# A change to a kernel

A Trainium2 kernel in raw Bass. Each change is traced through the code before it is run; then its result is given, and at the end why.

## The inputs

From the reference program:

~~~python
kernel_name = 'mk_gnn_preln_d2_gnn_r8_59b4fa'
~~~

The reference program's inputs, by name, type and shape:

~~~text
x: float32 [6250, 128]
src: int32 [106250]
dst: int32 [106250]
edge_type_16: int32 [106250]
L0_gnn_W1: float32 [128, 128]
L0_gnn_b1: float32 [128]
L0_gnn_W2: float32 [128, 128]
L0_gnn_b2: float32 [128]
L1_gnn_edge_emb_W: float32 [16, 32]
L1_gnn_msg_W: float32 [128, 160]
L1_gnn_msg_b: float32 [128]
L1_gnn_upd_W: float32 [128, 128]
L1_gnn_upd_b: float32 [128]
L1_gnn_ln_g: float32 [128]
L1_gnn_ln_b: float32 [128]
~~~

## The kernel

This version passes the check below. Parts that the changes do not touch are left out, as marked.

~~~python
import concourse.bass as bass
from concourse import mybir
from contextlib import ExitStack
from collections import namedtuple
P = 128
C = 8
GE = C * P
GROUPS_STEP = 4
STEPS_MAIN = 13
BLOCK_C = GROUPS_STEP * C
GROUPS = 2 * STEPS_MAIN * GROUPS_STEP
Early = namedtuple("Early", "start v blocks groups first")
def gnn_program(nc, N, x, src, dst, first_dst, etype_cols, etype, W1T, b1, W2T, b2, embT, msgWT, msg_b,
                updWT, upd_b, ln_g, ln_b, out):
    fp32 = mybir.dt.float32
    fp16 = mybir.dt.float16
# ... lines 17 to 20 left out
    AX = mybir.AxisListType
    F = x.shape[1]
    TILES = x.shape[0] // P
    SPILL = 3
    BUCKETS = TILES + SPILL
# ... lines 26 to 28 left out
    NB = (B + 4, B + 4, B)
    OFF = (0, NB[0], NB[0] + NB[1])
    SORTED = max(NB)
    EXTRA = SORTED - B
    FIRST = tuple(n * GROUPS_STEP for n in NB)
    NG = tuple(GROUPS - f for f in FIRST)
    GOFF = (0, NG[0], NG[0] + NG[1])
    FIRST_GROUP = B * GROUPS_STEP
    BLOCK_COLS = SORTED * BLOCK_C
    WIN_G, WIN_B = P, 2 * P
    WINDOWS = TILES + 1
    COLS = WINDOWS * P + P
    UNITS = []
    while sum(map(len, UNITS)) < BUCKETS:
        at = sum(map(len, UNITS))
# ... lines 44 to 49 stand in the diff
    SLOTS = 3
    DIGIT = 16
    assert WIN_B == DIGIT * DIGIT
    STEPS = TILES // STEP
# ... lines 54 to 56 left out
    NEAR_SLOTS, RING = 3, 6
    PAIR_UNITS = []
    while sum(map(len, PAIR_UNITS)) < BUCKETS:
        at = sum(map(len, PAIR_UNITS))
        PAIR_UNITS.append(range(at, at + (4 if len(PAIR_UNITS) < 4 else 3)))
    PAIR = 2 * U
    PAIRED = NB[1] // 2 * PAIR
# ... lines 64 to 67 left out
    with ctx:
        def sb(name, shape, dt=fp32):
            return ctx.enter_context(nc.sbuf_tensor(name, shape, dt))
        def sem(name):
            return ctx.enter_context(nc.semaphore(name))
# ... lines 73 to 78 left out
        h2_tab = nc.dram_tensor("h2_tab", (P, TILES, F), fp32, kind="Internal").ap()
        near_tab = nc.dram_tensor("near_tab", (NB[0], P, BUCKETS, WIN_B), bf16, kind="Internal").ap()
        count_tab = nc.dram_tensor("count_tab", (TILES, P), fp32, kind="Internal").ap()
        src_tab = nc.dram_tensor("src_tab", (B, BUCKETS, P), bf16, kind="Internal").ap()
        type_tab = nc.dram_tensor("type_tab", (B, BUCKETS, P), bf16, kind="Internal").ap()
# ... lines 84 to 86 left out
        dst_all = sb("dst_all", [P, GROUPS * C], i32)
        base_all = sb("base_all", [P, GROUPS], i32)
# ... lines 89 to 94 stand in the diff
        slot_dst = sb("slot_dst", [P, B * BUCKETS])
        slot_src2 = [sb(f"slot_src2{k}", [P, BUCKETS, 2], bf16) for k in range(2)]
        slot_dst2 = [sb(f"slot_dst2{k}", [P, BUCKETS, 2], bf16) for k in range(2)]
        rel_pairs = sb("rel_pairs", [P, GROUPS * C - PAIRS_FROM, 2], bf16)
        rel_last = sb("rel_last", [P, EXTRA * BLOCK_C])
        far_block = sb("far_block", [P, EXTRA * BLOCK_C])
        far_group = sb("far_group", [P, EXTRA * BLOCK_C])
# ... lines 102 to 149 left out
        cnt = x_or_cnt[:, :]
# ... lines 151 to 172 left out
            def take(shape, dt=fp32, size=4):
                a, at[0] = carve(region, at[0], shape, dt, size)
                return a
            return take
        region_a = sb("region_a", [P, 6300])
        take = carver(region_a)
        dst_hot = [take([P, J, WIN_B], bf16, 2) for _ in range(2)]
        dst_hot.append(src_in_all[:, :].rearrange("p (j f) -> p j f", f=WIN_B))
        near = [take([P, J, WIN_B], bf16, 2) for _ in range(NEAR_SLOTS)]
        BC = BLOCK_C
# ... lines 183 to 185 left out
        sort_small = take([P, 4, BC])
        split_codes = [take([P, 2 * BC, 2], fp16, 2) for _ in range(2)]
        slot_pairs = take([P, BC, 2], fp16, 2)
        rel_i = take([P, 3, BC], i32)
# ... lines 190 to 192 left out
        take = carver(region_a)
        near_in = [take([P, 2 * len(PAIR_UNITS[0]) * WIN_B], bf16, 2) for _ in range(RING)]
        take = carver(region_a)
        dst_hot_f = [take([P, J, WIN_B]) for _ in range(2)]
        messages = [take([P, J, F]) for _ in range(2)]
        take = carver(region_a)
        hslot = [take([P, n, F]) for _, n in HALVES]
        rslot = [take([P, n, F]) for _, n in HALVES]
        take = carver(region_a)
        wide = HALVES[0][1]
        h_u = [take([P, wide, F]) for _ in range(SLOTS)]
        r_u = [take([P, wide, F]) for _ in range(SLOTS)]
        o_u = [take([P, wide, F]) for _ in range(SLOTS)]
        take = carver(region_a)
        h_t, r_t, o_t = ([take([P, wide, F]) for _ in range(4)] for _ in range(3))
# ... lines 208 to 220 stand in the diff
        h_e = [take([P, wide, F]) for _ in range(2)]
        r_e = h_e
        h2_e = [take([P, wide, F]) for _ in range(2)]
        o_e = [take([P, wide, F]) for _ in range(2)]
        turned = [take([P, wide * P]) for _ in range(2)]
        parts_e = [take([P, wide, K3 * F], bf16, 2) for _ in range(2)]
        btypes_in = [take([P, J * P], bf16, 2) for _ in range(2)]
        take = carver(region_b)
        types_in = [take([P, GE], i32) for _ in range(2)]
        types_hot = [take([P, GE], bf16, 2) for _ in range(2)]
# ... lines 231 to 239 stand in the diff
        bsum_ps = [[banks[:, k, 0:WIN_B] for k in own] for own in ((1, 3), (1, 4), (1, 1))]
        pair_ps = [banks[:, k, 0:2 * WIN_B].rearrange("p (b f) -> p b f", f=WIN_B) for k in (1, 4)]
        spill_ps = [banks[:, k, 0:2 * WIN_B].rearrange("p (b f) -> p b f", f=WIN_B) for k in (5, 6)]
        bcnt_ps = banks[:, 2, 0:WIN_B]
        code_T_ps = banks[0:BUCKETS, 2, 256:512]
        digits_ps = banks[0:DIGIT, 2, 0:DIGIT]
        before_ps = banks[:, 2, 64:64 + TP]
        table_ps = banks[:, 2, 128:128 + 2 * BUCKETS]
# ... lines 248 to 265 left out
        consts = sem("consts")
        cleared = sem("cleared")
        dve_step = sem("dve_step")
# ... lines 269 to 294 left out
        near_stored = sems("near_stored", NEAR_SLOTS)
        near_loaded = sems("near_loaded", RING)
# ... lines 297 to 303 stand in the diff
        block_counted = sem("block_counted")
        coded_ready = sem("coded_ready")
# ... lines 306 to 363 left out
        again_stored = sem("again_stored")
        EDGE_LOADS = 4 * 16
# ... lines 366 to 372 stand in the diff
        FB_ALL = GROUPS * WINDOWS
        FB_ADDS = GROUPS * (3 * WINDOWS + 1)
# ... lines 375 to 383 left out
        class Steps:
            def __init__(self, eng):
                self.eng, self.base, self.n = eng, 0, 0
            def done(self, ins):
                ins.then_inc(dve_step, 1)
                self.n += 1
            def wait(self):
                self.eng.wait_ge(dve_step, self.base + self.n)
# ... lines 392 to 431 left out
        def early_units(layer):
            half = node_of(FIRST[layer])
# ... lines 434 to 510 left out
        def _(sp):
            sp.dma_start(src_all[:, :], src).then_inc(edges_in, 16)
            sp.dma_start(dst_all[:, :], dst).then_inc(edges_in, 16)
            sp.dma_start(base_all[:, :], first_dst.partition_broadcast(P)).then_inc(edges_in, 16)
            sp.dma_start(far[:, 0:BLOCK_COLS].bitcast(i32), etype_cols[:, 0:BLOCK_COLS]).then_inc(edges_in, 16)
# ... lines 516 to 522 left out
            sp.wait_ge(cleared, 4)
# ... lines 524 to 584 left out
            def load_unit(b, u):
                slots = len(UNITS[u]) * P
                for tab_, to in ((src_tab, src_in), (type_tab, btypes_in)):
                    sp.dma_start(to[u % 2][:, 0:slots],
                                 tab_[bass.ds(b, 1), UNITS[u][0]:UNITS[u][-1] + 1, :].rearrange("a t s -> a (t s)")
                                 .broadcast_to([P, slots])).then_inc(src_loaded[u % 2], 16)
# ... lines 591 to 714 left out
        def _(pool):
            def iota(to, pattern, base, mult):
                nc.gpsimd.iota(to, pattern, base=base, channel_multiplier=mult,
                               allow_small_or_imprecise_dtypes=True).then_inc(consts, 1)
# ... lines 719 to 723 left out
            iota(tile_row[:, :], [[1, TP]], 0, 0)
            iota(part_no[:, :], [[0, 1]], 0, 1)
            iota(part_i[:, 0:1], [[0, 1]], 0, 1)
            nc.gpsimd.memset(ones_b[:, :], 1.0).then_inc(consts, 1)
            nc.gpsimd.memset(eps[:, :], EPS).then_inc(consts, 1)
            nc.gpsimd.memset(ones[:, :], 1.0).then_inc(consts, 1)
            nc.gpsimd.memset(below[:, :], 1.0).then_inc(cleared, 1)
# ... lines 731 to 737 stand in the diff
                                    base=0, pattern=[[-1, P]], channel_multiplier=1).then_inc(consts, 1)
            nc.gpsimd.affine_select(out=below[:, :], in_=below[:, :], compare_op=ALU.is_gt, fill=0.0,
                                    base=0, pattern=[[1, P]], channel_multiplier=-1).then_inc(consts, 1)
# ... lines 741 to 744 left out
            def clear_sums(layer):
# ... lines 746 to 753 left out
                nc.gpsimd.memset(agg[:, TILES * P:], 0.0).then_inc(sums_cleared, 1)
# ... lines 755 to 764 left out
            def gather(layer, to, cols, done):
                for c in range(C):
                    nc.gpsimd.indirect_dma_start(
                        out=to[:, c, :], out_offset=None, in_=tab[layer],
                        in_offset=bass.IndirectOffsetOnAxis(ap=cols[:, c:c + 1], axis=0)).then_inc(done, 16)
# ... lines 770 to 785 left out
            for layer in range(LAYERS):
                to = rows_f if layer == 2 else rows
                for k in range(NG[layer]):
# ... lines 789 to 802 left out
                    if this.n == 1:
                        for h in range(2):
                            pool.wait_ge(h_ready[h], 2 * STEPS)
                        nc.gpsimd.memset(cnt, 0.0).then_inc(sums_cleared, 1)
# ... lines 807 to 825 left out
        def _(act):
# ... lines 827 to 837 left out
            def first_parts(i, h, layer, what, value):
                what.then_inc(h_ready[h], 1)
                act.wait_ge(h_ready[h], i * 2 + (layer * 2 * STEPS + 1))
                nc.scalar.activation(htab[:, tiles(i, h), part(0)], value[h], ACT.Copy).then_inc(h_ready[h], 1)
            x_tiles = lambda j, t: xres[:, t, :]
            def make_rows():
                act.wait_ge(code_T_stored, 32 * B)
                for v in range(NV + 1):
# ... lines 846 to 854 left out
                    if v > 0:
                        act.wait_ge(rows_scaled, v)
                        nc.scalar.activation(htab[:, in_unit(v - 1), part(0)], h_u[(v - 1) % SLOTS][:, 0:len(tiles_of(v - 1)), :],
                                             ACT.Copy).then_inc(first_part, 1)
# ... lines 859 to 874 left out
            def source_turned(i):
# ... lines 876 to 880 left out
                nc.scalar.activation(turned[i % 2][:, 0:n], ps[:, 0:n], ACT.Copy).then_inc(turn_read, 1)
            def source_products(i):
# ... lines 883 to 888 left out
                nc.scalar.activation(o_of(i)[:, 0:n, :], ps[:, 0:n, :], ACT.Copy).then_inc(y_read, 1)
# ... lines 890 to 892 left out
            def source_first(i):
# ... lines 894 to 897 left out
                nc.scalar.activation(parts_of(i)[:, :, part(0)], o_of(i)[:, 0:n, :], ACT.Copy).then_inc(first_part, 1)
            def source_second(i):
                n = len(tiles_of(ORDER[1][i]))
                act.wait_ge(rest_made, NV + i + 1)
                nc.scalar.activation(parts_of(i)[:, :, part(1)], r_of(i)[:, 0:n, :], ACT.Copy).then_inc(second_part, 1)
# ... lines 903 to 915 left out
            def sources_again():
                for i, e in enumerate(EARLY[1]):
# ... lines 918 to 925 left out
                    nc.scalar.activation(turned[0][:, 0:n * P], early_turn_ps[:, 0:n * P], ACT.Copy).then_inc(again, 1)
                    act.wait_ge(again, first + 16)
                    nc.scalar.activation(o_e[0][:, 0:n, :], early_y_ps[:, 0:n, :], ACT.Copy).then_inc(again, 1)
                    act.wait_ge(again, first + 17)
                    nc.scalar.activation(parts_e[0][:, 0:n, part(0)], o_e[0][:, 0:n, :], ACT.Copy).then_inc(again, 1)
                    act.wait_ge(again, first + 19)
                    nc.scalar.activation(parts_e[0][:, 0:n, part(1)], r_e[0][:, 0:n, :], ACT.Copy).then_inc(again, 1)
# ... lines 933 to 968 left out
            def tail_last():
                for s in range(NE[2], NV + 1):
                    if s < NV:
# ... lines 972 to 992 stand in the diff
                    act.wait_ge(unit_summed, n - NEAR_SLOTS + 1)
                    act.wait_ge(near_stored[slot], 16 * (n // NEAR_SLOTS))
                for h, (at, most) in enumerate(NEAR_HALVES):
                    own = min(most, m - at)
                    act.wait_ge(near_built, 2 * n + h + 1)
                    nc.scalar.activation(near[slot][:, at:at + own, :], near_ps[h][:, 0:own, :], ACT.Copy)\
                        .then_inc(near_made, 1)
            for layer in range(LAYERS):
                def step(b, first):
                    c = Count(act, layer, b, first)
# ... lines 1003 to 1010 stand in the diff
                            continue
                        early_last(b * U + u)
# ... lines 1013 to 1041 left out
        def _(pe):
# ... lines 1043 to 1054 left out
            def window_count(s):
                for c in range(C):
                    mm(cnt_ps[0], ones_b[:, :], hot_b[s][:, c, :], c == 0, c == C - 1)
# ... lines 1058 to 1061 left out
            def sort_before(n):
                pe.wait_ge(in_tile_ready, n)
# ... lines 1064 to 1071 left out
            def sort_turn(n):
                pe.wait_ge(consts, CONSTS)
# ... lines 1074 to 1085 left out
            def block_count(b):
# ... lines 1087 to 1089 left out
                mm(bcnt_ps, ones[0:DIGIT, :], spread.rearrange("p a b -> p (a b)")).then_inc(block_counted, 1)
            def row_tile(first, t):
                return t if t < TILES else bass.ds(first + (t - TILES), 1)
            def near_build(n, h):
                u, slot = n % U, n % 3
# ... lines 1095 to 1118 left out
            def pick(c, u, j):
                t, slots = UNITS[u][j], slice(j * P, (j + 1) * P)
                left = src_hot[u % 2][:, slots]
# ... lines 1122 to 1159 left out
            pe.wait_ge(consts, CONSTS)
# ... lines 1161 to 1167 left out
            for layer in range(LAYERS):
# ... lines 1169 to 1192 left out
                def loaded_unit(n, firsts):
# ... lines 1194 to 1197 left out
                    to, from_ = pair_ps[pair % 2], near_slot(n)
# ... lines 1199 to 1214 left out
                def step(b, first):
# ... lines 1216 to 1222 left out
                    for u in range(U):
# ... lines 1224 to 1264 left out
                        if layer == 2 and unit_at(k) is not None:
                            i, half = unit_at(k)
# ... lines 1267 to 1290 left out
                with pe.If(far_n > 0):
                    def fb_group(g, first):
# ... lines 1293 to 1295 left out
                        def fb_window(w, first):
                            if layer == 2:
                                pe.wait_ge(fb_msgs, g + 1)
                            else:
# ... lines 1300 to 1306 stand in the diff
                    if layer > 0:
                        for i, e in enumerate(EARLY[layer]):
# ... lines 1309 to 1342 left out
                for v in range(NV):
# ... lines 1344 to 1349 left out
                    if v == 1:
                        pe.wait_ge(count_rows_in, 32)
                        pe.wait_ge(rinv_ready, 1)
                        mm(degree_ps[:, SOON:], count_rows[:, :], ident[0:TILES, SOON:TILES]).then_inc(degree_done, 1)
        @block.vector
        def _(dve):
            steps = Steps(dve)
            V = nc.vector
            def chained(*instructions):
                for make in instructions:
                    steps.done(make())
                    steps.wait()
# ... lines 1362 to 1367 left out
            def mean_and_var():
                steps.wait()
# ... lines 1370 to 1372 left out
                steps.wait()
# ... lines 1374 to 1376 left out
                steps.wait()
                V.scalar_tensor_tensor(out=var[:, :], in0=var[:, :], scalar=1.0 / F, in1=std[:, :],
                                       op0=ALU.mult, op1=ALU.add).then_inc(stats_ready, 1)
            def make_norm(k):
                dve.wait_ge(std_ready, k + 1)
                chained(lambda: V.reciprocal(rstd[k][:, :], std[:, :]))
                V.scalar_tensor_tensor(out=nmr[k][:, :], in0=mean[:, :], scalar=-1.0, in1=rstd[k][:, :],
                                       op0=ALU.mult, op1=ALU.mult).then_inc(norm_ready, 1)
            def rests(i, layer, value, first=False):
                for h in range(2):
# ... lines 1387 to 1389 left out
                    V.tensor_tensor(rslot[h], value[h], htab[:, tiles(i, h), part(0)], ALU.subtract).then_inc(rest_h[h], 1)
# ... lines 1391 to 1406 left out
            int_a, int_b = (spare_rows[:, k * BLOCK_COLS:(k + 1) * BLOCK_COLS].bitcast(i32) for k in range(2))
            float_c = rows[1][:, :, :].rearrange("p c f -> p (c f)").bitcast(fp32)[:, 0:BLOCK_COLS]
            types_i = far[:, 0:BLOCK_COLS].bitcast(i32)
            block_src, block_rel = src_all[:, 0:BLOCK_COLS], rel[:, 0:BLOCK_COLS]
            extra = slice(B * BC, SORTED * BC)
            by_block = lambda a: a.rearrange("p (n c) -> p n c", c=BC)
            first_of_block = lambda a: a[:, FIRST_GROUP:FIRST_GROUP + EXTRA * GROUPS_STEP]\
                .rearrange("p (n g) -> p n g", g=GROUPS_STEP)[:, :, 0:1].broadcast_to([P, EXTRA, BC])
# ... lines 1415 to 1427 stand in the diff
                    chained(lambda: V.tensor_tensor(int_a, int_a, int_b, ALU.add),
                            lambda: V.tensor_copy(codes[:, 0, :], int_a))
                elif k == 2:
                    chained(lambda: V.tensor_tensor(per_group(rel), per_group(dst_all),
                                                    base_all[:, :].unsqueeze(2).broadcast_to([P, GROUPS, C]), ALU.subtract))
                elif k == 3:
                    chained(lambda: V.tensor_single_scalar(float_c, block_rel, 0.0, op=ALU.is_ge),
                            lambda: V.scalar_tensor_tensor(out=float_c, in0=block_rel, scalar=float(WIN_B - 1), in1=float_c,
                                                           op0=ALU.is_le, op1=ALU.mult))
                elif k == 4:
# ... lines 1438 to 1441 left out
                elif k == 5:
                    chained(lambda: V.tensor_tensor(by_block(float_c[:, 0:EXTRA * BC]), by_block(dst_all[:, extra]),
# ... lines 1444 to 1446 left out
                        lambda: V.scalar_tensor_tensor(out=float_c[:, 0:EXTRA * BC], in0=rel_last[:, :], scalar=float(WIN_B - 1),
                                                       in1=float_c[:, 0:EXTRA * BC], op0=ALU.is_le, op1=ALU.mult),
                        lambda: V.scalar_tensor_tensor(out=codes[:, 1, extra], in0=rel_last[:, :], scalar=1.0,
                                                       in1=float_c[:, 0:EXTRA * BC], op0=ALU.add, op1=ALU.mult))
                else:
                    V.tensor_copy(rel_pairs[:, :, :], rel[:, PAIRS_FROM:].unsqueeze(2)
                                  .broadcast_to([P, GROUPS * C - PAIRS_FROM, 2])).then_inc(edges_read, 1)
            twos = lambda a: a.rearrange("p i (k two) -> p i k two", two=2)
            def of_pairs(to, numbers, pairs, op):
                n, size = to.shape[1], to.shape[2]
                return V.tensor_tensor(twos(to), twos(numbers), pairs.unsqueeze(2).broadcast_to([P, n, size // 2, 2]), op)
            by_tile = lambda row: row.unsqueeze(1).broadcast_to([P, T, BC])
            every = lambda row, n: row[:, :].unsqueeze(1).broadcast_to([P, n, row.shape[1]])
            def sort_tiles(b):
# ... lines 1461 to 1502 stand in the diff
                                         .broadcast_to([P, 2 * BC, 2])))
            def make_digit_hot(b):
                if b > 0:
                    dve.wait_ge(digits_done, b)
                steps.wait()
                of_pairs(digit_hot, columns_b[:, 0:DIGIT].unsqueeze(1).broadcast_to([P, 2 * BC, DIGIT]), digit_pairs,
                         ALU.is_equal).then_inc(digit_hot_ready, 1)
            def make_spread(b):
                dve.wait_ge(digits_done, b + 1)
                if b > 0:
                    dve.wait_ge(block_counted, b)
                V.tensor_tensor(spread, digits_ps.unsqueeze(1).broadcast_to([DIGIT, DIGIT, DIGIT]), digit_mask[:, :, :], ALU.mult)\
# ... lines 1515 to 1531 stand in the diff
                    steps.done(V.scalar_tensor_tensor(out=slot_pairs, in0=pair(spill), scalar=float(-P), in1=pair(rank),
                                                      op0=ALU.mult, op1=ALU.add))
                    steps.wait()
                    own = dve.value_load(first_tile[0:1, bass.ds(b * GROUPS_STEP, 1)], min_val=0, max_val=TILES - SPILL)
# ... lines 1536 to 1542 stand in the diff
                for at in range(0, BC, C):
                    last = of_pairs(slot_hot[:, at:at + C, :], every(columns1_h, C), slot_pairs[:, at:at + C, :], ALU.is_equal)
                last.then_inc(coded_ready, 1)
            def sort_slots(b, n):
                dve.wait_ge(table_done, n)
                M = BUCKETS
                if b < B:
                    steps.done(V.tensor_copy(slot_dst[:, b * M:(b + 1) * M], table_ps[:, M:2 * M]))
                steps.done(V.tensor_copy(slot_dst2[b % 2][:, :, :], table_ps[:, M:2 * M].unsqueeze(2).broadcast_to([P, M, 2])))
# ... lines 1552 to 1578 left out
            def make_hots(n):
                b, u = divmod(n, U)
                slot, m = n % 3, len(UNITS[u])
# ... lines 1582 to 1584 left out
                if u == 0:
                    steps.wait()
# ... lines 1587 to 1590 left out
            dve.wait_ge(consts, CONSTS)
# ... lines 1592 to 1599 left out
            own = None
            sort_first(1)
# ... lines 1602 to 1611 stand in the diff
                    sort_ranks(0)
                elif i == 4:
                    own = sort_codes(0, 0)
                if i < STEPS:
                    third_parts(i, 0)
            sort_codes(0, 1, own)
# ... lines 1618 to 1620 left out
            types_of_rows(0)
            types_of_rows(1)
# ... lines 1623 to 1629 stand in the diff
                                       cols.unsqueeze(2).broadcast_to([P, C, P]), ALU.is_equal)
            all_of = lambda row, v: row[:, :].unsqueeze(1).broadcast_to([P, len(tiles_of(v)), F])
            def add_sum(to, ps, t):
                return V.scalar_tensor_tensor(out=to, in0=ps, scalar=rinv[:, t:t + 1], in1=to, op0=ALU.mult, op1=ALU.add)
            def add_b2(v):
                for t in tiles_of(v):
                    last = V.scalar_tensor_tensor(out=xres[:, t, :], in0=b2_all[:, :], scalar=has[:, t:t + 1],
                                                  in1=xres[:, t, :], op0=ALU.mult, op1=ALU.add)
# ... lines 1638 to 1641 left out
            def unit_stats(i):
                v = ORDER[1][i]
                dve.wait_ge(products_done, NV + i + 1)
                steps.wait()
# ... lines 1646 to 1666 left out
            def unit_moments(layer, i):
                own = in_unit(ORDER[layer][i])
                steps.wait()
                steps.done(spread_of(own))
                steps.wait()
                steps.done(squares_of(own))
                steps.wait()
# ... lines 1674 to 1720 left out
            def rows_again():
                for i, e in enumerate(EARLY[1]):
# ... lines 1723 to 1749 left out
                    V.tensor_tensor(r_e[0][:, 0:n, :], o_e[0][:, 0:n, :], parts_e[0][:, 0:n, part(0)], ALU.subtract).then_inc(again, 1)
# ... lines 1751 to 1767 left out
            def last_scaled(i):
# ... lines 1769 to 1771 left out
                V.tensor_tensor(z_e[i % 3][:, 0:n, :], z_e[i % 3][:, 0:n, :], all_of(g_all, v), ALU.mult).then_inc(z_scaled, 1)
# ... lines 1773 to 1785 left out
            def last_again():
                for i, e in enumerate(EARLY[2]):
# ... lines 1788 to 1811 left out
                    V.tensor_tensor(z[:, 0:n, :], z[:, 0:n, :], all_of(g_all, e.v), ALU.mult).then_inc(again, 1)
# ... lines 1813 to 1815 left out
            def far_edges(piece):
# ... lines 1817 to 1820 left out
                if piece == 0:
                    steps.wait()
# ... lines 1823 to 1826 left out
                    steps.wait()
# ... lines 1828 to 1846 left out
                elif piece == 3:
                    own, beyond = mask[:, 0:EXTRA * BC], spare[:, 0:EXTRA * BC]
# ... lines 1849 to 1867 left out
                else:
                    dve.wait_ge(limits_made, 1)
                    base, low, high = (mask[:, k * GROUPS:(k + 1) * GROUPS] for k in range(3))
# ... lines 1871 to 1877 left out
                    V.tensor_single_scalar(far_one[:, :], far_max[:, 0:1], 0.0, op=ALU.is_ge).then_inc(far_ready, 1)
            now = (NB[0] - B) * BC
            far_n = None
            for layer in range(LAYERS):
                def window_add(at, size, ps, cps, groups, blocks, added, counted, spill=None):
                    base = dve.value_load(base_all[0:1, bass.ds(at, 1)], min_val=0, max_val=N)
# ... lines 1884 to 1891 left out
                    if layer == 0:
# ... lines 1893 to 1896 left out
                        V.tensor_tensor(cnt[:, window], cnt[:, window], cps, ALU.add).then_inc(counted, 1)
                def group_add(k, blocks):
                    this = Group(layer, k)
                    dve.wait_ge(summed[this.ring], this.done)
                    slot = this.slot if layer else 0
                    window_add(this.g, WIN_G, sum_ps[slot], cnt_ps[slot], this.n, blocks, group_added, group_counted)
                    if layer == 2 and unit_at(k) is not None:
                        i, half = unit_at(k)
# ... lines 1905 to 1909 left out
                def block_add(b, groups):
# ... lines 1911 to 1917 left out
                    spill = spill_ps[b // 2 % 2][:, b % 2, :] if layer == 1 and b * U < PAIRED else None
# ... lines 1919 to 1922 left out
                def main(b, first):
# ... lines 1924 to 1961 left out
                    def sort_step(u):
                        if u == 0:
                            if b == 0:
                                sort_own()
                                sort_ranks(1)
                            if b + 1 < SORTED:
                                owns.append(sort_codes(b + 1, 0))
                            make_digit_hot(b)
                        elif u == 1:
                            if b < B:
                                sort_turned(b, b + 1, 32 * b if b else None)
                            if b + 1 < SORTED:
                                sort_codes(b + 1, 1, owns[-1])
                            if b + 2 < SORTED:
                                sort_tiles(b + 2)
                        elif u == 2 and b + 1 < SORTED:
                            sort_hot()
                        elif u == 3 and b + 1 < NB[0]:
                            digits_of(b + 1)
                        elif u == 5:
                            if b + 1 < SORTED:
                                dve.wait_ge(table_done, b + 2)
                            if b + 2 < SORTED:
                                sort_first(b + 3)
                            make_spread(b)
# ... lines 1987 to 1995 stand in the diff
                        if b == NB[0] - 1 and u >= 3:
                            far_edges(u - 3)
# ... lines 1998 to 2035 left out
                owns = []
# ... lines 2037 to 2045 left out
                if layer == 0:
                    dve.wait_ge(far_known, 1)
# ... lines 2048 to 2053 stand in the diff
                    def fb_group(g, first):
                        V.tensor_copy(fb_idx_cols[:, :], src_all[:, bass.ds(g * C, C)]).then_inc(fb_idx, 1)
                        if layer == 2:
                            dve.wait_ge(fb_types_in, g * 16 + 16)
                            make_types_hot(0).then_inc(fb_types_hot, 1)
                        dve.wait_ge(fb_gathered, g * (16 * C) + 16 * C * (layer * GROUPS + 1))
# ... lines 2060 to 2071 stand in the diff
                            V.tensor_tensor(agg[:, window], agg[:, window], sum_ps[0], ALU.add).then_inc(fb_added, 1)
                            if layer == 0:
                                V.tensor_tensor(cnt[:, window], cnt[:, window], cnt_ps[0], ALU.add).then_inc(fb_added, 1)
# ... lines 2075 to 2092 left out
                def unit_rest(v):
# ... lines 2094 to 2097 left out
                    V.tensor_tensor(r_u[v % SLOTS][:, 0:n, :], h_u[v % SLOTS][:, 0:n, :], htab[:, in_unit(v), part(0)],
                                    ALU.subtract).then_inc(rest_made, 1)
                def unit_third(v):
                    dve.wait_ge(second_part, v + 1)
                    V.tensor_tensor(htab[:, in_unit(v), part(2)], r_u[v % SLOTS][:, 0:len(tiles_of(v)), :],
                                    htab[:, in_unit(v), part(1)], ALU.subtract).then_inc(parts_ready[UNITS_POST[v][1]], 1)
# ... lines 2104 to 2141 left out
def kernel(**inputs):
# ... lines 2143 to 2147 left out
    N, F = a["x"].shape
# ... lines 2149 to 2180 left out
~~~

## The check

Each version is built for the chip and then run in the instruction-level simulator with its race detector on. The run must end, and the outputs must be finite and agree with the reference within bounds. A version can fail by a data race, a semaphore race, a deadlock, NaN or inf, wrong values, a read of memory that it has not written, or a refusal by the build. The simulator fills memory that was never written with NaN and refuses most reads of bytes that still belong to an earlier tile.

## Change 1, to the kernel above

~~~diff
--- before.py
+++ after.py
@@ -44,6 +44,7 @@
         UNITS.append(range(at, at + (7 if len(UNITS) < 4 else 6)))
     U, J = len(UNITS), 7
     assert sum(map(len, UNITS)) == BUCKETS and U % 2 == 0
+    assert BLOCK_C == 32 and TILES == 49
     assert N + WIN_G <= COLS and N - 1 + WIN_B <= COLS
     HALVES = ((0, 4), (4, 3))
     STEP = 7
@@ -89,6 +90,7 @@
         rel = sb("rel", [P, GROUPS * C])
         far = sb("far", [P, GROUPS * C])
         tile_no = sb("tile_no", [P, BLOCK_COLS, 2], fp16)
+        tile_flat = sb("tile_flat", [P, BLOCK_COLS], fp16)
         codes = sb("codes", [P, 2, BLOCK_COLS], fp16)
         first_tile = sb("first_tile", [P, GROUPS], i32)
         rank1 = sb("rank1", [P, BLOCK_COLS])
@@ -208,13 +210,14 @@
         region_b = sb("region_b", [P, 6528])
         take = carver(region_b)
         BC, T = BLOCK_C, TILES
-        BC1 = BC + 2
-        SCAN_TILES = 13
-        tile_ext, ranks_ext = (take([P, T, BC1], fp16, 2) for _ in range(2))
-        scan_mask = take([P, SCAN_TILES, BC1], fp16, 2)
         TP = T + T % 2
+        earlier = take([P, BC, TP], fp16, 2)
+        same = take([P, BC, BC], fp16, 2)
+        up_to = take([P, BC, BC], fp16, 2)
+        before_row = take([P, TP], fp16, 2)
         tile_by_col = take([P, BC, TP], fp16, 2)
-        in_tile, in_ranks = tile_ext[:, :, 2:], ranks_ext[:, :, 2:]
+        tile_row = take([P, TP], fp16, 2)
+        digit_mask = take([DIGIT, DIGIT, DIGIT], bf16, 2)
         coded = take([P, BC, 2 * BUCKETS], fp16, 2)
         slot_hot = take([P, BC, P], fp16, 2)
         take = carver(region_b)
@@ -231,9 +234,7 @@
         btypes_hot = [take([P, J * P], bf16, 2) for _ in range(2)]
         z_e = [take([P, wide, F]) for _ in range(3)]
         limits = sb("limits", [P, 2, GROUPS])
-        SCANS = [slice(t, min(t + SCAN_TILES, T)) for t in range(0, T, SCAN_TILES)]
-        tile_row = sb("tile_row", [P, TP], fp16)
-        digit_mask = sb("digit_mask", [DIGIT, DIGIT, DIGIT], bf16)
+        all_w = limits[:, 0, 0:C]
         banks = ctx.enter_context(nc.psum_tensor("banks", [P, 8, 512], fp32))
         sum_ps = [banks[:, 0, 2 * s * P:(2 * s + 1) * P] for s in range(2)]
         cnt_ps = [banks[:, 0, (2 * s + 1) * P:(2 * s + 2) * P] for s in range(2)]
@@ -297,7 +298,7 @@
         messages_ready = sem("messages_ready")
         in_tile_ready = sem("in_tile_ready")
         before_done = sem("before_done")
-        in_row_ready = sem("in_row_ready")
+        counts_cleared = sem("counts_cleared")
         digit_hot_ready = sem("digit_hot_ready")
         digits_done = sem("digits_done")
         spread_ready = sem("spread_ready")
@@ -366,7 +367,7 @@
         WEIGHT_LOADS = (11 + P // TYPES) * 16
         UNITS_POST = [(i, h) for i in range(STEPS) for h in range(2)]
         NV = len(UNITS_POST)
-        CONSTS = 14
+        CONSTS = 15
         SOON = STEP
         MARGIN = 40
         APART = 7
@@ -731,7 +732,10 @@
             nc.gpsimd.memset(ident[:, :], 0.0).then_inc(cleared, 1)
             nc.gpsimd.memset(b1_row[:, :], 0.0).then_inc(cleared, 1)
             nc.gpsimd.memset(digit_mask[:, :, :], 0.0).then_inc(cleared, 1)
-            pool.wait_ge(cleared, 4)
+            nc.gpsimd.memset(up_to, 1.0).then_inc(cleared, 1)
+            pool.wait_ge(cleared, 5)
+            nc.gpsimd.affine_select(out=up_to, in_=up_to, compare_op=ALU.is_ge, fill=0.0,
+                                    base=0, pattern=[[1, BC], [-1, BC]], channel_multiplier=0).then_inc(consts, 1)
             nc.gpsimd.affine_select(out=digit_mask[:, :, :], in_=digit_mask[:, :, :], compare_op=ALU.not_equal, fill=1.0,
                                     base=0, pattern=[[-1, DIGIT], [0, DIGIT]], channel_multiplier=1).then_inc(consts, 1)
             nc.gpsimd.affine_select(out=ident[:, :], in_=ident[:, :], compare_op=ALU.not_equal, fill=1.0,
@@ -972,21 +976,13 @@
                         standard_deviation(2, s)
                     if s > NE[2]:
                         last_rows(s - 1)
-            def tile_rows(n, pieces):
-                act.wait_ge(in_tile_ready, n)
-                for k in pieces:
-                    own = SCANS[k]
-                    nc.scalar.activation(in_tile[:, own, :], tile_by_col[:, :, own].rearrange("p c t -> p t c"), ACT.Copy)\
-                        .then_inc(in_row_ready, 1)
             act.wait_ge(consts, CONSTS)
-            tile_rows(1, range(4))
             make_std(1)
             for i in range(STEPS):
                 for h in range(2):
                     if i > 0:
                         act.wait_ge(rest_h[h], i)
                     first_parts(i, h, 0, normalise(i, h, hslot, ACT.Relu, x_tiles, 0), hslot)
-            tile_rows(2, range(4))
             def near_of(n):
                 slot, m = n % NEAR_SLOTS, len(UNITS[n % U])
                 if n >= NEAR_SLOTS:
@@ -1003,8 +999,6 @@
                     for u in range(U):
                         if layer == 0:
                             near_of(b * U + u)
-                            if u in (2, 3) and b + 2 < SORTED:
-                                tile_rows(b + 3, (2 * u - 4, 2 * u - 3))
                             continue
                         if layer == 1:
                             early_sources(b * U + u)
@@ -1300,7 +1294,7 @@
                                 pe.wait_ge(fb_gathered, g * (16 * C) + 16 * C * (layer * GROUPS + 1))
                             pe.wait_ge(fb_hot, g * WINDOWS + w + (layer * FB_ALL + 1))
                             if layer == 0:
-                                window_count(0)
+                                window_count(1)
                             window_sum(layer, 0).then_inc(fb_summed, 1)
                         loop(pe, WINDOWS, fb_window)
                     loop(pe, GROUPS, fb_group)
@@ -1415,13 +1409,12 @@
             block_src, block_rel = src_all[:, 0:BLOCK_COLS], rel[:, 0:BLOCK_COLS]
             def edge_tiles():
                 dve.wait_ge(edges_in, EDGE_LOADS)
-                steps.done(V.memset(scan_mask, 1.0))
-                steps.done(V.memset(tile_ext[:, :, 0:2], 0.0))
                 chained(lambda: V.tensor_single_scalar(int_a, block_src, 7, op=ALU.arith_shift_right),
                         lambda: V.tensor_copy(tile_no[:, :, :], int_a.unsqueeze(2).broadcast_to([P, BLOCK_COLS, 2])))
-                steps.done(V.memset(scan_mask[:, :, 0:1], 0.0))
+                steps.done(V.tensor_copy(tile_flat[:, :], int_a))
             def edge_codes(k):
                 if k == 0:
+                    steps.wait()
                     chained(lambda: V.tensor_single_scalar(int_a, block_src, P - 1, op=ALU.bitwise_and))
                     chained(lambda: V.tensor_single_scalar(int_b, types_i, 7, op=ALU.logical_shift_left))
                 elif k == 1:
@@ -1461,42 +1454,27 @@
                 of_pairs(tile_by_col, every(tile_row, BC), tile_no[:, b * BC:(b + 1) * BC, :], ALU.is_equal).then_inc(in_tile_ready, 1)
             def sort_first(n):
                 dve.wait_ge(before_done, n)
-                steps.done(V.tensor_copy(tile_ext[:, :, 1], before_ps[:, 0:T]))
-            def sort_scan(n, pieces):
-                if pieces[0] == 0:
-                    steps.wait()
-                flat = lambda a: a.rearrange("p t c -> p (t c)")
-                for k in pieces:
-                    own = SCANS[k]
-                    dve.wait_ge(in_row_ready, 4 * n + k - 3)
-                    steps.done(V.tensor_tensor_scan(flat(ranks_ext[:, own, :]), flat(scan_mask[:, 0:own.stop - own.start, :]), flat(tile_ext[:, own, :]),
-                                                    0.0, ALU.mult, ALU.add))
+                steps.done(V.tensor_copy(before_row, before_ps))
+            def sort_same(b, piece):
+                cols = slice(b * BC, (b + 1) * BC)
+                if piece == 0:
+                    steps.done(of_pairs(same, every(tile_flat[:, cols], BC), tile_no[:, cols, :], ALU.is_equal))
+                    return
+                steps.wait()
+                steps.done(V.tensor_tensor(same, same, up_to, ALU.mult))
             def sort_own():
                 steps.wait()
-                steps.done(V.tensor_tensor(in_ranks, in_ranks, in_tile, ALU.mult))
+                steps.done(V.tensor_tensor(earlier, tile_by_col, before_row.unsqueeze(1).broadcast_to([P, BC, TP]), ALU.mult))
+                steps.done(V.tensor_tensor(same[:, :, 0:16], same[:, :, 0:16], same[:, :, 16:32], ALU.add))
             def sort_ranks(b):
-                left = T
-                while left > 13:
-                    half = left // 2
+                for to, from_, at, n in ((earlier, earlier, 26, 24), (earlier, same, 0, 16), (earlier, earlier, 14, 12)):
                     steps.wait()
-                    steps.done(V.tensor_tensor(in_ranks[:, 0:half, :], in_ranks[:, 0:half, :], in_ranks[:, left - half:left, :], ALU.add))
-                    left -= half
-                steps.wait()
-                chained(lambda: V.tensor_reduce(out=rank1[:, b * BC:(b + 1) * BC],
-                                                in_=in_ranks[:, 0:left, :].rearrange("p t c -> p c t"), axis=AX.X, op=ALU.add))
+                    steps.done(V.tensor_tensor(to[:, :, 0:n], to[:, :, 0:n], from_[:, :, at:at + n], ALU.add))
+                chained(lambda: V.tensor_reduce(out=rank1[:, b * BC:(b + 1) * BC], in_=earlier[:, :, 0:14], axis=AX.X, op=ALU.add))
             def digits_of(b):
-                near, placed, spill, above = (sort_small[:, i, :] for i in range(4))
                 here = rel_last[:, (b - B) * BC:(b - B + 1) * BC] if b >= B else rel[:, b * BC:(b + 1) * BC]
-                first = first_tile[:, b * GROUPS_STEP:b * GROUPS_STEP + 1]
-                chained(lambda: V.tensor_tensor(above, tile_no[:, b * BC:(b + 1) * BC, 0], first.broadcast_to([P, BC]),
-                                                ALU.subtract),
-                        lambda: V.scalar_tensor_tensor(out=placed, in0=above, scalar=0.0, in1=spill, op0=ALU.is_ge, op1=ALU.mult),
-                        lambda: V.scalar_tensor_tensor(out=placed, in0=above, scalar=float(SPILL - 1), in1=placed,
-                                                       op0=ALU.is_le, op1=ALU.mult),
-                        lambda: V.tensor_tensor(placed, placed, near, ALU.add),
-                        lambda: V.scalar_tensor_tensor(out=above, in0=here, scalar=1.0, in1=placed, op0=ALU.add, op1=ALU.mult),
-                        lambda: V.tensor_single_scalar(rel_i[:, 0, :], above, -1.0, op=ALU.add),
-                        lambda: V.tensor_single_scalar(rel_i[:, 1, :], rel_i[:, 0, :], 4, op=ALU.arith_shift_right))
+                chained(lambda: V.tensor_copy(rel_i[:, 0, :], here))
+                steps.done(V.tensor_single_scalar(rel_i[:, 1, :], rel_i[:, 0, :], 4, op=ALU.arith_shift_right))
                 steps.done(V.tensor_single_scalar(rel_i[:, 2, :], rel_i[:, 0, :], DIGIT - 1, op=ALU.bitwise_and))
                 steps.wait()
                 steps.done(V.tensor_copy(digit_pairs, rel_i[:, 1:3, :].rearrange("p k c -> p (k c)").unsqueeze(2)
@@ -1515,17 +1493,16 @@
                     .then_inc(spread_ready, 1)
             def sort_codes(b, k, own=None):
                 rank = rank1[:, bass.ds(b * BC, BC)]
-                near, beyond, spill, slot = (sort_small[:, i, :] for i in range(4))
+                near, spill = (sort_small[:, i, :] for i in (0, 2))
                 pair = lambda a: a.unsqueeze(2).broadcast_to([P, BC, 2])
                 by_code = lambda a: a.rearrange("p (k c) two -> p k c two", k=2)
                 block_codes = codes[:, :, b * BC:(b + 1) * BC].unsqueeze(3).broadcast_to([P, 2, BC, 2])
                 two = lambda a: pair(a).unsqueeze(1).broadcast_to([P, 2, BC, 2])
                 if k == 0:
                     steps.done(V.tensor_single_scalar(near, rank, float(P), op=ALU.is_le))
-                    steps.done(V.tensor_single_scalar(beyond, rank, float(P), op=ALU.is_gt))
                     steps.wait()
-                    steps.done(V.scalar_tensor_tensor(out=spill, in0=rank, scalar=float(2 * P), in1=beyond,
-                                                      op0=ALU.is_le, op1=ALU.mult))
+                    steps.done(V.scalar_tensor_tensor(out=spill, in0=rank, scalar=float(2 * P), in1=near,
+                                                      op0=ALU.is_le, op1=ALU.subtract))
                     steps.done(V.tensor_tensor(by_code(split_codes[0]), block_codes, two(near), ALU.mult))
                     steps.wait()
                     steps.done(V.tensor_tensor(by_code(split_codes[1]), block_codes, two(spill), ALU.mult))
@@ -1536,7 +1513,7 @@
                 cols = slice(k * BC, (k + 1) * BC)
                 at = k * BUCKETS
                 chained(lambda: of_pairs(coded[:, :, at:at + TP], tile_by_col, split_codes[0][:, cols, :], ALU.mult))
-                steps.done(V.tensor_tensor(coded[:, :, at + T:at + BUCKETS], in_tile[:, bass.ds(own, SPILL), :].rearrange("p t c -> p c t"),
+                steps.done(V.tensor_tensor(coded[:, :, at + T:at + BUCKETS], tile_by_col[:, :, bass.ds(own, SPILL)],
                                            split_codes[1][:, cols, 0:1].broadcast_to([P, BC, SPILL]), ALU.mult))
                 return own
             def sort_hot():
@@ -1602,10 +1579,8 @@
             for i in range(STEPS + 1):
                 if i < STEPS:
                     rests(i, 0, hslot, i == 0)
-                if i == 0:
-                    sort_scan(1, (0, 1))
-                elif i == 1:
-                    sort_scan(1, (2, 3))
+                if i < 2:
+                    sort_same(0, i)
                 elif i == 2:
                     sort_own()
                 elif i == 3:
@@ -1623,7 +1598,8 @@
             sort_first(2)
             sort_slots(0, 1)
             make_hots(0)
-            sort_scan(2, (0, 1, 2, 3))
+            sort_same(1, 0)
+            sort_same(1, 1)
             def make_hot(layer, s, cols):
                 to = hot[s][:, :, :] if layer == 2 else hot_b[s]
                 return V.tensor_tensor(to, (columns if layer == 2 else columns_b)[:, :].unsqueeze(1).broadcast_to([P, C, P]),
@@ -1987,9 +1963,9 @@
                             if b + 1 < SORTED:
                                 sort_slots(b + 1, b + 2)
                             if b + 2 < SORTED:
-                                sort_scan(b + 3, (0, 1))
+                                sort_same(b + 2, 0)
                         elif u == 6 and b + 2 < SORTED:
-                            sort_scan(b + 3, (2, 3))
+                            sort_same(b + 2, 1)
                             sort_own()
                         elif u == 7 and b + 2 < SORTED:
                             sort_ranks(b + 2)
@@ -2048,6 +2024,9 @@
                     far_n = dve.value_load(flag[0:1, 0:1], min_val=0, max_val=P)
                 with dve.If(far_n > 0):
                     ADDS = 3 * WINDOWS + 1
+                    if layer == 0:
+                        V.memset(cnt, 0.0).then_inc(counts_cleared, 1)
+                        dve.wait_ge(counts_cleared, 1)
                     if layer == 2:
                         V.tensor_copy(far[:, extra], far_group[:, :]).then_inc(far_swapped, 1)
                         dve.wait_ge(far_swapped, 1)
@@ -2060,12 +2039,18 @@
                         if layer == 2:
                             dve.wait_ge(fb_types_done, g + 1)
                             V.tensor_tensor(rows_f[0], type_ps, rows_f[0], ALU.add).then_inc(fb_pre, 1)
+                        if layer == 0:
+                            V.tensor_copy(all_w, dst_all[:, bass.ds(g * C, C)])
                         V.tensor_copy(far_w[:, :], far[:, bass.ds(g * C, C)]).then_inc(fb_added, 1)
                         def fb_window(w, first):
                             at = g * WINDOWS + w + (layer * FB_ALL + 1)
                             dve.wait_ge(fb_added, g * ADDS + w * 3 + (layer * ADDS * GROUPS + 1))
+                            if layer == 0:
+                                make_hot(layer, 1, all_w)
                             make_hot(layer, 0, far_w[:, :]).then_inc(fb_hot, 1)
                             dve.wait_ge(fb_hot, at)
+                            if layer == 0:
+                                V.tensor_single_scalar(all_w, all_w, float(-P), op=ALU.add)
                             V.tensor_single_scalar(far_w[:, :], far_w[:, :], float(-P), op=ALU.add).then_inc(fb_added, 1)
                             dve.wait_ge(fb_summed, at)
                             window = bass.ds(w * P, P)
~~~

### Trace

1. Hunks in order.
   - Assert `BLOCK_C == 32 and TILES == 49`.
   - New SBUF tensor `tile_flat`, fp16.
   - `region_b` re-carved: `tile_ext`, `ranks_ext` and `scan_mask` go; `earlier`, `same`, `up_to`, `before_row` come; `tile_row` and `digit_mask` move in.
   - `all_w` becomes an alias of `limits[:, 0, 0:C]`.
   - `in_row_ready` is replaced by `counts_cleared`; `CONSTS` goes 14 to 15.
   - Pool builds `up_to`; `cleared` reaches 5.
   - ACT loses `tile_rows`.
   - PE's fallback count reads `hot_b[1]`.
   - `edge_tiles` fills `tile_flat`, and `edge_codes(0)` gains a wait.
   - Scan functions become `sort_same`, `sort_own` and `sort_ranks`; `digits_of` loses the placement mask.
   - `sort_codes` computes `spill` from `near`, and takes its spill one-hot from `tile_by_col` instead of `in_tile`.
   - Call sites follow; the fallback clears `cnt` and recounts all edges.

2. Space in `region_b`, with TP = 50 and BUCKETS = 52. In bytes: 3200 + 2048 + 2048 + 100 + 3200 + 100 + 512 + 6656 + 8192 = 26056. The region holds 6528 × 4 = 26112, so it fits. Rounding the two 100-byte pieces up to 128 gives exactly 26112. The body of `carve` is left out, so how a `[DIGIT, ...]` shape is cut is not visible.

3. Constants. Is some count short? One new `affine_select` increments `consts`, so 15 matches. `pool.wait_ge(cleared, 5)` covers `below`, `ident`, `b1_row`, `digit_mask` and `up_to`. `sp.wait_ge(cleared, 4)` stays at 4. The new increment is issued fifth on the same Pool queue, which the Trainium skill, on the tensor engine and queues, calls strict FIFO, so the first four are still the old ones. No different increment is intended to meet that wait.

4. Mask and `same`. The pattern gives i − j ≥ 0, so `up_to[i][j]` is 1 for j ≤ i. `of_pairs(same, every(tile_flat[:, cols], BC), tile_no[:, cols, :], ALU.is_equal)` compares tile j with tile i. The product counts same-tile columns up to and including i, as the inclusive scan did.

5. Folding. `earlier` has 50 columns. The first trip adds 26..49 into 0..23, leaving 0..25. The second adds `same[0:16]`, already folded from 32 by `sort_own`. The third adds 14..25 into 0..11, leaving 0..13, and the reduce reads `0:14`. Nothing is dropped or counted twice. Each trip begins with `steps.wait()`. Ranks up to 256 are exact in fp16, and larger ones need only stay above 256.

6. `before_row` copies all 50 columns of `before_ps`. Is column 49 written? The matmul is in left-out lines; `tile_by_col` has 50 columns and `before_ps` is declared with TP, so nothing printed shows an unwritten column.

7. Spill: (rank ≤ 256) − (rank ≤ 128) is 1 for 129..256 only. `near` is written before the `steps.wait()` that precedes its read. The slot value for rank 300 is 300, which matches no column. This closes.

8. Block timing of `tile_by_col`. In main trip b = 0, u = 0: `sort_own` and `sort_ranks(1)` need block 1; `sort_first(2)` and both `sort_same(1, ...)` calls ran in the prologue. At u = 1 `sort_codes(1, 1)` reads block 1, then `sort_tiles(2)` writes block 2. At u = 5, 6, 7 `sort_first(3)`, `sort_same(2, ...)`, `sort_own` and `sort_ranks(2)` use block 2. A middle trip b shifts the calls at u = 1 and at u = 5, 6, 7 by b, while `sort_own` and `sort_ranks(1)` at u = 0 run only for b = 0; the last sorting trip is guarded by `b + 2 < SORTED`. The values belong to the right block.

9. Does anything order the new read of `tile_by_col` with its next write? The end of `sort_codes` is:
   `chained(lambda: of_pairs(coded[:, :, at:at + TP], tile_by_col, ...))`
   `steps.done(V.tensor_tensor(coded[:, :, at + T:at + BUCKETS], tile_by_col[:, :, bass.ds(own, SPILL)], ...))`
   `return own`
   The first read is followed by `steps.wait()` inside `chained`. The second only increments `dve_step`. Before the change it read `in_tile`, a different buffer; now it reads `tile_by_col`.

10. At u == 1 the next call is `sort_tiles(b + 2)`, guarded by `if b + 2 < SORTED`. Its body is one line, 1461: `of_pairs(tile_by_col, every(tile_row, BC), ...)`, with no wait before it. So for b = 0 the spill read for block 1 and the write of block 2 are adjacent DVE instructions over the same bytes, with no semaphore between. For a middle b the pair recurs.

11. Is in-order issue enough? The Trainium skill, on VectorE, describes a drain between operations, but also says that it is not a data-visibility fence and that an operation that is not held starts earlier. It gives no explicit rule for write-after-read. The kernel itself guards such pairs on DVE. `dve.wait_ge(fb_hot, at)` stands between the read of `far_w` in `make_hot` and its decrement. The new `steps.wait()` in `edge_codes(0)` stands between the copy that reads `int_a` and the instruction that overwrites it. The pair in step 10 has no such guard. The suspicion stays open toward a race; it depends on whether the detector counts same-engine write-after-read.

12. Removed ACT work. `tile_rows` read `tile_by_col` and raised `in_row_ready`; its only printed waiter was `sort_scan`, also gone. No printed wait is stranded. PE's read for `before_ps` is settled by `dve.wait_ge(before_done, n)`.

13. `same` reuse: `sort_same(b + 2, 0)` at u == 5 follows the previous `sort_ranks`, whose last operation is `chained`. `earlier` likewise. `sort_own` waits before reading `same` and `before_row`. Ordered.

14. Lifetime of `digit_mask` at bytes 10696..11208. Its last reader is `make_spread` in layer 0. The overlapping `o_e` of `early_sources` belongs to layer 1 on the printed lines. No earlier overwrite is visible.

15. Counts. `digits_of` now uses raw `rel`; a value outside 0..255 has a high digit that matches nothing. Edges that are not placed are now counted in the main pass, so the fallback clears `cnt` with a waited `counts_cleared` and recounts from `dst_all` over all groups. This is consistent.

16. Fallback buffers. The `all_w` copy precedes `far_w`'s copy with its `fb_added` increment, and the window waits for that. `make_hot(layer, 1, all_w)` precedes the `fb_hot` increment on the same FIFO queue, and PE waits for it before `window_count(1)`. The decrement follows `dve.wait_ge(fb_hot, at)`, and the next window's wait counts three increments, so it covers the decrement. `limits` was last read by `far_edges`, before `far_n`.

17. Weighing. Arithmetic, space and counts hold. The one place with no closing line is the spill read of `tile_by_col` followed directly by `sort_tiles`, a write-after-read on DVE met at b = 0, u = 1 and repeated each block. It would be certain on every schedule if the detector demands a wait, as the guards in step 11 suggest; strict FIFO order is what could still make it harmless. The forecast is a data race, with moderate confidence.

Verdict before the run: it fails with a data race (chance of passing: 44 in 100).

### Result

The version failed with a data race.

~~~text
RaceCondition: Single-core race (core 0)
READ(region_b) without proper synchronization with prior op WRITE(region_b) which is DVE instruction #99, but this READ is only synchronized with DVE instructions through #98.
Prior Instruction I-25995 : DVE TensorTensor wait:S[dve_step]>=45 out=[dt.float16@region_b_set:[[13056, 128], [50, 32], [1, 12]]] in=[dt.float16@region_b_set:[[13056, 128], [50, 32], [1, 12]], dt.float16@region_b_set+14:[[13056, 128], [50, 32], [1, 12]]] op=AluOpType.add  update:S[dve_step]++1
Current Instruction I-25996 : DVE TensorReduce out=[dt.float32@rank1_set:[[544, 128], [1, 32]]] in=[dt.float16@region_b_set:[[13056, 128], [50, 32], [1, 14]]] op=AluOpType.add axis=AxisListType.X  update:S[dve_step]++1
~~~

## Trying a fix

The message sets the TensorReduce into rank1 against the TensorTensor before it, DVE instruction #99, which writes columns 0..11 of `earlier` from offset 14. It is the third add in `sort_ranks`. Each add has `steps.wait()` in front, but the loop ends on `steps.done`, and `chained` waits only after the reduce. So `in_=earlier[:, :, 0:14]` is synchronized only through #98. The change dropped the `steps.wait()` that stood before `chained`. A repair must wait for the third add, once, after the loop. The same slip, an operation left pending before a conflicting one, stands at the end of `sort_codes`: the spill copy now reads `tile_by_col`, and `sort_tiles(b + 2)` overwrites it with no wait between. Chaining the copy covers every caller.

~~~diff
--- before.py
+++ after.py
@@ -1471,4 +1471,5 @@
                     steps.wait()
                     steps.done(V.tensor_tensor(to[:, :, 0:n], to[:, :, 0:n], from_[:, :, at:at + n], ALU.add))
+                steps.wait()
                 chained(lambda: V.tensor_reduce(out=rank1[:, b * BC:(b + 1) * BC], in_=earlier[:, :, 0:14], axis=AX.X, op=ALU.add))
             def digits_of(b):
@@ -1514,5 +1515,5 @@
                 at = k * BUCKETS
                 chained(lambda: of_pairs(coded[:, :, at:at + TP], tile_by_col, split_codes[0][:, cols, :], ALU.mult))
-                steps.done(V.tensor_tensor(coded[:, :, at + T:at + BUCKETS], tile_by_col[:, :, bass.ds(own, SPILL)],
+                chained(lambda: V.tensor_tensor(coded[:, :, at + T:at + BUCKETS], tile_by_col[:, :, bass.ds(own, SPILL)],
                                            split_codes[1][:, cols, 0:1].broadcast_to([P, BC, SPILL]), ALU.mult))
                 return own
~~~

The new wait counts the third add before the reduce reads it, and the chained spill copy ends before `sort_tiles` can write `tile_by_col`. Neither edit alters an increment, a value or a space total, and both waits are for increments already issued on DVE, so no deadlock should follow. The remaining risk is a fault that the early stop hid: the re-carved `region_b`, column 49 of `before_ps`, or a left-out use. A pass is more likely than not. Chance of passing: 80 in 100.

The patched version passed the check.

The run confirms that the two waits suffice in the simulator; the patched version was not run on a chip. The wait before the reduce cures the reported fault. No run tested the `sort_codes` hunk alone, so its need is not proven. It also waits where `b + 2 < SORTED` is false and no `sort_tiles` follows. The rest of change 1 stands.

## Why change 1 failed

`chained` waits after each instruction and never before the first, so if the read it opens with depends on a write still pending, a wait that covers that write, or an explicit drain, must stand before it. The body of `chained` shows the order, and the message shows that the detector asks for that wait. Before the change, a `steps.wait()` directly above the reduce gave it.

The Trainium skill on VectorE agrees that DRAIN does not make a same-engine read-after-write safe. Its stale reads are of other shapes, so damage on a chip is possible but not run.

The trace in hindsight. The forecast was right, but by a wrong cause: steps 9 to 11 blamed the spill read of `tile_by_col` before `sort_tiles`.

Step 17 is false: "The one place with no closing line is the spill read". The reduce after the last fold has none either. Step 5 stopped at "Each trip begins with `steps.wait()`" and overlooked that the reduce is outside the loop.

The sums recount correctly: 26056, 26112, and folds 50 to 26 to 14.

The patched version also puts a wait after the spill read, so whether the detector would reject that pair is not run. Its pass settles space and constants in the simulator; no printed line shows whether the fallback ran. Steps 2, 6 and 16 leaned on left-out lines.

To carry over. When a helper waits only after each instruction, check the first instruction passed to it: if it reads what a pending DVE instruction writes, a wait that covers that write, or an explicit drain, must stand between the two, as a wait does between the last fold and the reduce here.
